# A change to a kernel

A Trainium2 kernel in raw Bass. Each change is traced through the code before it is run; then its result is given, and at the end why.

## The inputs

The reference program's inputs, by name, type and shape:

~~~text
L0_attn_x: float32 [1, 2048, 128]
L0_attn_time_decay: float32 [128, 1]
L0_attn_time_first: float32 [128, 1]
L0_attn_time_mix: float32 [1, 1, 128]
L0_attn_Wk: float32 [128, 128]
L0_attn_Wv: float32 [128, 128]
L0_attn_Wr: float32 [128, 128]
L0_attn_Wo: float32 [128, 128]
L0_ffn_Wg: float32 [128, 8]
L0_ffn_bg: float32 [8]
L0_ffn_W1: float32 [8, 128, 512]
L0_ffn_b1: float32 [8, 512]
L0_ffn_W2: float32 [8, 512, 128]
L0_ffn_b2: float32 [8, 128]
L0_ffn_Ws1: float32 [1, 128, 512]
L0_ffn_bs1: float32 [1, 512]
L0_ffn_Ws2: float32 [1, 512, 128]
L0_ffn_bs2: float32 [1, 128]
L0_c: float32 [1, 128]
L0_wmod: float32 [128, 768]
L1_attn_Wq: float32 [128, 128]
L1_attn_bq: float32 [128]
L1_attn_Wk: float32 [128, 128]
L1_attn_bk: float32 [128]
L1_attn_Wv: float32 [128, 128]
L1_attn_bv: float32 [128]
L1_ffn_router_w: float32 [8, 128]
L1_ffn_wg: float32 [8, 128, 512]
L1_ffn_wu: float32 [8, 128, 512]
L1_ffn_wd: float32 [8, 512, 128]
L1_c: float32 [1, 128]
L1_wmod: float32 [128, 768]
~~~

## The kernel

This version passes the check below. Parts that the changes do not touch are left out, as marked.

~~~python
from contextlib import ExitStack, contextmanager
import concourse.bass as bass
from concourse import mybir
F32 = mybir.dt.float32
BF16 = mybir.dt.bfloat16
I32 = mybir.dt.int32
ALU = mybir.AluOpType
ACT = mybir.ActivationFunctionType
AX = mybir.AxisListType
D = 128
NT = 2048
TB = 512
NB = NT // TB
NTILE = NT // 128
E = 8
F = 512
FC = F // 128
H = 16
DK = D // H
CAP = int(1.25 * NT / E)
LN_EPS = 1e-5
BIG = 3.0e38
QUAD = 4
NQ = H // QUAD
# ... lines 25 to 28 left out
ROUNDS = NBITS // ROUND_BITS
NCAND = 2 ** ROUND_BITS - 1
ST = -(-CAP // 128)
NO_SLOT = 2 * E * ST * 128
ROW = D + 2
XW = 256
XT = 2 * NT // XW + E - 1
XB = 4
# ... lines 37 to 41 left out
def blk(b, n=TB):
    return slice(b * n, (b + 1) * n)
def ln_tensor(pe, S, k, mean_ps, var_ps):
# ... lines 45 to 49 left out
    def variance(b):
# ... lines 51 to 53 left out
        for u in range(4):
            last = pe.matmul(var_ps[b % 2][:, u:u + 1], S.sq[:, b % 2, blk(u, 128)], S.mean_w[:, 0:1], start=True, stop=True)
        last.then_inc(S.ln_var, 1)
    def spread(b):
        pe.wait_ge(S.ln_inverse, 4 * k + b + 1)
        for u in range(4):
            last = pe.matmul(var_ps[b % 2][:, blk(u, 128)], S.inv_sd[:, 4 * b + u:4 * b + u + 1].to_broadcast([128, 128]),
# ... lines 61 to 114 left out
def stage_mix(nc, S, A):
    with ExitStack() as ctx:
        sb = lambda n, s, d=F32: ctx.enter_context(nc.sbuf_tensor(n, s, d))
        ps = lambda n: ctx.enter_context(nc.psum_tensor(n, [128, TB], F32))
# ... lines 119 to 136 left out
        k_ps, v_ps, r_ps, o_ps = ps("k_ps"), ps("v_ps"), ps("r_ps"), ps("o_ps")
        decay, first, one_m_tm = small[:, 0:1], small[:, 1:2], small[:, 2:3]
        silu_c, c_exp = small[:, 4:6], small[:, 6:8]
        sem = S.sem
# ... lines 141 to 146 left out
        def _(pool):
# ... lines 148 to 160 left out
        def _(sp):
# ... lines 162 to 177 left out
        def _(pe):
            pe.wait_ge(w_in, 32)
            pe.wait_ge(silu_done, 1)
            for layer in range(2):
                for j in range(6):
                    last = pe.matmul(o_ps[:, 6 * layer + j:6 * layer + j + 1], wmod[:, layer, blk(j, 128)],
# ... lines 184 to 199 left out
        def _(act):
# ... lines 201 to 208 left out
            for b in range(NB):
# ... lines 210 to 215 left out
                act.activation(r_exp[:, b % 2, :], r_ps[:, :], ACT.Exp, scale=-1.0).then_inc(kvr_read, 1)
        @block.vector
        def _(dve):
# ... lines 219 to 295 left out
def router_tensor(pe, S, logits_ps, router_w, h_done, done):
    for t in range(NTILE):
        pe.wait_ge(S.h_ready, h_done + t // (NTILE // NB) + 1)
        last = pe.matmul(logits_ps[:, blk(t, E)], h_tile(S, t), router_w, start=True, stop=True)
    last.then_inc(done, 1)
def top2_vector(dve, S, link, R, to_exp, exped):
# ... lines 302 to 309 left out
    def pick(src, top, hot):
# ... lines 311 to 324 left out
        self.rest = sb(f"rt{k}_rest", [128, NTILE, E])
# ... lines 326 to 329 left out
def stage_gelu_moe(nc, S, A):
    with ExitStack() as ctx:
        sb = lambda n, s, d=F32: ctx.enter_context(nc.sbuf_tensor(n, s, d))
        ps = lambda n: ctx.enter_context(nc.psum_tensor(n, [128, TB], F32))
# ... lines 334 to 348 left out
        slot = sb("slot0", [128, 2, NTILE], I32)
# ... lines 350 to 367 left out
        sem = S.sem
# ... lines 369 to 385 left out
        def _(sp):
# ... lines 387 to 400 left out
        def _(pe):
# ... lines 402 to 404 left out
            for b in range(NB):
                for u in range(4):
                    last = pe.transpose(hid_ps[b][:, blk(u, 128)], h_tile(S, 4 * b + u), S.ident)
                last.then_inc(h_turned, 1)
# ... lines 409 to 426 left out
            at = [0]
# ... lines 428 to 457 left out
            for t in range(XT):
# ... lines 459 to 462 left out
                for c in range(2):
                    last = pe.transpose(y_ps[2 + t % 2][:, blk(c, 128)], slot_rows[:, 2 * t + c, 0:D], S.ident)
                last.then_inc(x_turned, 1)
# ... lines 466 to 473 left out
            def back(i, k):
# ... lines 475 to 477 left out
                for c in range(2):
                    for f in range(FC):
                        last = pe.matmul(y_ps[p][:, blk(c, D)], hid[FC * p + f][:, blk(c, 128)],
                                         wx[k][:, F + f * D:F + (f + 1) * D], start=(f == 0), stop=(f == FC - 1))
                last.then_inc(y_ready, 1)
# ... lines 483 to 491 left out
            for b in range(NB):
                pe.wait_ge(S.y_in[b], 16)
                for u in range(4):
                    last = pe.transpose(hid_ps[b][:, blk(u, 128)], y_tok[:, 4 * b + u, :], S.ident)
                last.then_inc(y_turned, 1)
        @block.scalar
        def _(act):
            ln_scalar(act, S, 1, var_ps)
            act.wait_ge(to_exp, 1)
            act.activation(R.p[:, :, :], R.p[:, :, :], ACT.Exp).then_inc(exped, 1)
# ... lines 502 to 517 left out
            def tile(i, k):
                w, p = wx[k], k % 2
                for f in range(FC):
                    act.wait_ge(y_ready, i * XB + (k + 1))
                    act.wait_ge(hid_ready, i * (XB * FC) + (FC * k + f + 17))
                    act.activation(hid[FC * p + f][:, 0:XW], hid_ps[f][:, 0:XW], ACT.Gelu,
                                   bias=w[:, F + FC * D + f:F + FC * D + f + 1]).then_inc(gelu_done, 1)
# ... lines 525 to 530 left out
        def _(dve):
# ... lines 532 to 565 left out
            for k, hot in enumerate((R.rest, R.hot)):
                link(dve.tensor_tensor(R.p[:, :, :], hot[:, :, :], slot_ps.rearrange("p (e c) -> p c e", e=E), ALU.mult))
                link(dve.tensor_reduce(slot_f[:, k, :], R.p[:, :, :], AX.X, ALU.add))
                dve.tensor_copy(slot[:, k, :], slot_f[:, k, :]).then_inc(slot_ready, 1)
# ... lines 570 to 573 left out
            def scale(i, k, first):
# ... lines 575 to 578 left out
                at = i * (2 * XB) + 2 * k
                dve.tensor_copy(ids[p][:, :], slot_rows[:, bass.ds(at, 2), D + 1].bitcast(I32)).then_inc(scaled, 1)
# ... lines 581 to 604 left out
        def _(pool):
            for i in range(NQ):
                pool.memset(S.kop[:, 2 * i:2 * i + 2, :].bitcast(I32), TWO_BF16_ONES).then_inc(S.k_ones, 1)
            pool.wait_ge(S.k_ones, NQ)
            def gather_weights(p, rows):
                pool.indirect_dma_start(wx[p][:, :], None, A["wx0"], bass.IndirectOffsetOnAxis(rows, 0)).then_inc(wx_in[p], 16)
# ... lines 611 to 622 left out
            def tile(i, k, more):
                p = k % 2
                early(pool, i * XB + (k + 3))
                early(pool, i * (4 * XB) + (4 * k + 4))
                pool.wait_ge(S.dram_init, 64)
                pool.wait_ge(y_scaled, i * XB + (k + 3))
                pool.wait_ge(scaled, i * (4 * XB) + (4 * k + 4))
                for c in range(2):
                    pool.indirect_dma_start(A["y_sum0"], bass.IndirectOffsetOnAxis(ids[p][:, c:c + 1], 0), y_rows[p][:, c, :], None,
                                            compute_op=ALU.add).then_inc(added, 16)
                if more:
                    gather_weights(k, w_next[k][:, :])
                pool.wait_ge(added, i * (32 * XB) + 32 * (k + 1))
# ... lines 636 to 643 left out
KP = DK * len(Q_PARTS)
KM = KP + 3
VW = DK + 1
HEAD_B = 64
def stage_qkv(nc, S, A):
    with ExitStack() as ctx:
        sb = lambda n, s, d=F32: ctx.enter_context(nc.sbuf_tensor(n, s, d))
        ps = lambda n: ctx.enter_context(nc.psum_tensor(n, [128, TB], F32))
        wqkv = sb("wqkv", [128, 3, D])
        bvB = sb("bvB", [128, D])
        full = sb("qk_full", [128, 2, TB])
        parts = sb("parts_sb", [128, 2, 2, 3, TB], BF16)
        pick = sb("pick", [128, 2, 2, 3, HEAD_B + KP], BF16)
# ... lines 657 to 662 left out
        sem = S.sem
# ... lines 664 to 669 left out
        def _(sp):
            sp.dma_start(wqkv[:, :, :], A["wqkv"]).then_inc(w_in, 16)
            sp.dma_start(bvB[:, :], A["bv"].to_broadcast([128, D])).then_inc(w_in, 16)
            sp.dma_start(pick[:, :, :, :, :], A["pick"]).then_inc(pick_in, 16)
            sp.dma_start(one_col[:, :], A["one_col"]).then_inc(pick_in, 16)
            for b in range(NB):
                for j in range(2):
                    sp.wait_ge(part3, 2 * b + j + 1)
                    sp.dma_start(A["qk_parts"][j].rearrange("s d h t -> (d h) s t")[:, :, blk(b)],
                                 parts[:, b % 2, j, :, :]).then_inc(S.parts_out[b % 2], 16)
        @block.tensor
        def _(pe):
            ln_tensor(pe, S, 2, mean_ps, var_ps)
            pe.wait_ge(w_in, 32)
            def project(b):
# ... lines 685 to 692 left out
                for u in range(TB // 128):
                    last = pe.matmul(v_ps[b % 2][:, blk(u, 128)], h_tile(S, 4 * b + u), wqkv[:, 2, :], start=True, stop=True)
                last.then_inc(v_mm, 1)
            def place(b):
                for j in range(2):
                    pe.wait_ge(part3, 2 * b + j + 1)
                    for p in range(2):
# ... lines 700 to 702 left out
                        for s in range(3):
                            last = pe.matmul(pick_ps[n % 4][0:HEAD_B + KP, :], pick[:, j, p, s, :], parts[:, b % 2, j, s, :],
                                             start=(s == 0), stop=(s == 2))
                        last.then_inc(picked, 1)
# ... lines 707 to 717 left out
        def _(act):
            ln_scalar(act, S, 2, var_ps)
            act.wait_ge(S.k_ones, NQ)
            def place(b):
                for j, op in enumerate((S.qop, S.kop)):
                    for p in range(2):
                        n = 4 * b + 2 * j + p
                        act.wait_ge(picked, n + 1)
                        rows = slice(0, HEAD_B + KP)
                        if j == 0:
                            act.activation(op[rows, p, blk(b)], pick_ps[n % 4][rows, :], ACT.Copy).then_inc(placed, 1)
                        else:
                            act.activation(op[rows, p, blk(b)], pick_ps[n % 4][rows, :], ACT.Identity,
                                           bias=one_col[rows, :]).then_inc(placed, 1)
            for b in range(NB):
                for j in range(2):
                    n = 2 * b + j
                    act.wait_ge(full_done, n + 1)
                    if b >= 2:
                        act.wait_ge(S.parts_out[b % 2], 32 * (b // 2))
                        act.wait_ge(picked, 4 * (b - 1))
                    act.activation(parts[:, b % 2, j, 0, :], full[:, j, :], ACT.Copy).then_inc(part1, 1)
                for j in range(2):
                    n = 2 * b + j
                    act.wait_ge(rest_done, n + 1)
                    act.activation(parts[:, b % 2, j, 1, :], full[:, j, :], ACT.Copy).then_inc(part2, 1)
# ... lines 744 to 747 left out
        def _(dve):
# ... lines 749 to 752 left out
            for b in range(NB):
                for j in range(2):
# ... lines 755 to 758 left out
                    x = full[:, n % 2, :]
                    dve.tensor_scalar(x, qk_ps[j][:, :], S.cols[:, BQ + j:BQ + j + 1], None, ALU.add).then_inc(full_done, 1)
                dve.wait_ge(v_mm, b + 1)
                dve.tensor_tensor(S.v_all[:, 4 * b:4 * b + 4, :, 0:DK],
                                  v_ps[b % 2][:, :].rearrange("p (t h d) -> p t h d", t=4, d=DK),
                                  bvB[:, :].rearrange("p (h d) -> p h d", d=DK).unsqueeze(1).to_broadcast([128, 4, H, DK]),
                                  ALU.add).then_inc(v_done, 1)
                for j in range(2):
                    n = 2 * b + j
                    x = full[:, n % 2, :]
                    dve.wait_ge(part1, n + 1)
                    dve.tensor_tensor(x, x, parts[:, b % 2, j, 0, :], ALU.subtract).then_inc(rest_done, 1)
                for j in range(2):
                    n = 2 * b + j
# ... lines 773 to 796 stand in the diff
TURNS[len(CHUNKS)] = NU - 1
# ... lines 798 to 828 stand in the diff
def stage_attention(nc, S, A):
    with ExitStack() as ctx:
        sb = lambda n, s, d=F32: ctx.enter_context(nc.sbuf_tensor(n, s, d))
# ... lines 832 to 844 stand in the diff
        sem = S.sem
        causal_in, o_zeroed = sem("causal_in"), sem("o_zeroed")
        ops_in = [None] + [sem(f"ops_in{i}") for i in range(1, NQ)]
# ... lines 848 to 862 stand in the diff
                sp.dma_start(A["max_rows"][u].rearrange("a s p (r q) -> (a s p r) q", q=128),
                             max_turned[:, u % 2, :]).then_inc(max_stored, 16)
# ... lines 865 to 871 stand in the diff
                for j in range(QUAD):
                    sp.dma_start(A["attn_sums"][QUAD * i + j, :, blk(g)], o_sb[32 * j:32 * j + VW, u % 2, :]).then_inc(o_out[u % 2], 16)
            def sums(u):
                g = UNITS[u][1]
                sp.wait_ge(o_out[0], 64 * (u // 2 + 1))
                sp.wait_ge(o_out[1], 64 * ((u + 1) // 2))
                sp.dma_start(num[:, blk(g)], A["attn_sums"][:, 0:DK, blk(g)]).then_inc(sums_in[g], 16)
                sp.dma_start(den[:, blk(g)], A["attn_sums"][:, DK:VW, blk(g)].to_broadcast([H, DK, TB])).then_inc(sums_in[g], 16)
            for kind, u in dma_order:
                if kind == 0:
# ... lines 882 to 926 stand in the diff
                        turn(TURNS[n])
                        pe.wait_ge(turn_done, TURNS[n] + 1)
# ... lines 929 to 995 stand in the diff
                    dve.wait_ge(chunk_done, n + 1)
# ... lines 997 to 1007 stand in the diff
                                              ALU.mult, ALU.mult))
                dve.tensor_tensor(S.xT[:, blk(g)], S.xT[:, blk(g)], num[:, blk(g)], ALU.add).then_inc(S.x_ready, 1)
            dve.wait_ge(S.x_ready, 4 * NB)
# ... lines 1011 to 1034 stand in the diff
                        src, row, count = A["qk_parts"][0, Q_PARTS[kind], :, heads, :], DK * kind, DK
                    else:
                        m = 9 - kind
                        src = A["qk_parts"][1, 0:m, :, heads, :].rearrange("s d h t -> (s d) h t")
                        row, count = (0, 24, 40)[kind - 6], m * DK
                    op = S.qop if kind < 6 else S.kop
                    at = HEAD_B * a + row
                    pool.dma_start(op[at:at + count, 2 * i:2 * i + 2, :], src).then_inc(ops_in[i], 16)
            def split_max(u):
                k = u % 2
                nm = neg_max[:, k, :, :, :].rearrange("q r p a -> q a p r")
                part = lambda s: max_parts[:, k, :, s, :, :]
                rest = max_rest[:, :, :, :].rearrange("q r p a -> q a p r")
                pool.wait_ge(neg_max_ready, u + 1)
                if u >= 2:
                    pool.wait_ge(turn_ready, u - 1)
                pool.tensor_copy(part(0), nm).then_inc(split, 1)
                pool.wait_ge(split, 3 * u + 1)
                pool.tensor_tensor(rest, nm, part(0), ALU.subtract).then_inc(split, 1)
                pool.wait_ge(split, 3 * u + 2)
# ... lines 1055 to 1067 stand in the diff
        ps = lambda n: ctx.enter_context(nc.psum_tensor(n, [128, TB], F32))
        R = Routing(sb, 1)
        wr = sb("wr1", [128, E])
        token_id = sb("token_id", [128, NTILE], I32)
        w_t = sb("w_t", [128, 128])
        reach = sb("reach", [128, NCAND, 128])
        reached = sb("reached", [128, NCAND])
        hit = sb("hit", [128, 128])
        tie = sb("tie", [128, 128])
        rank = sb("rank", [128, 128])
        count = sb("count", [128, NCAND])
        need = sb("need", [128, 1])
        step = sb("step", [128, 1])
# ... lines 1081 to 1085 left out
        slot = sb("slot", [128, 2, NTILE], I32)
# ... lines 1087 to 1108 left out
        sem = S.sem
        rw_in, logits_done, to_exp, exped = sem("rw_in1"), sem("logits1"), sem("to_exp1"), sem("exped1")
        h_turned, h_first, h_rows = sem("h_turned"), sem("h_first"), sem("h_rows")
        weights_ready, turned, slots_ready, slots_turned = sem("weights1"), sem("turned1"), sem("slots1"), sem("slots_turned")
# ... lines 1113 to 1128 left out
        def _(sp):
# ... lines 1130 to 1140 left out
            for i in range(E // 2):
                sp.dma_start(slot_rows[:, blk(i, 2 * ST), :],
                             A["slots"][blk(i, 2 * ST * 128), :].rearrange("(c p) w -> p c w", p=128)).then_inc(rows_in[i], 16)
# ... lines 1144 to 1158 left out
        def _(pe):
# ... lines 1160 to 1162 left out
            for b in range(NB):
                for u in range(4):
                    last = pe.transpose(four_ps[b][:, blk(u, 128)], h_tile(S, 4 * b + u), S.ident)
                last.then_inc(h_turned, 1)
            pe.wait_ge(weights_ready, 1)
            pe.transpose(turn_ps, R.gate[:, :, :].rearrange("p e c -> p (e c)"), S.ident).then_inc(turned, 1)
            def total(n, weights, width):
                pe.wait_ge(counted, n)
                pe.matmul(total_ps[:, 0:width], weights, count[:, 0:width], start=True, stop=True).then_inc(totalled, 1)
# ... lines 1172 to 1180 left out
            for e in range(E):
# ... lines 1182 to 1185 left out
                for c in range(ST):
                    last = pe.transpose(t_ps[e % 2][:, blk(c, 128)], slot_rows[:, ST * e + c, 0:D], S.ident)
                last.then_inc(x_turned, 1)
# ... lines 1189 to 1198 left out
            def back(i, p):
# ... lines 1200 to 1202 left out
                for c in range(ST):
                    n = min(128, CAP - 128 * c)
                    for f in range(FC):
                        last = pe.matmul(y_ps[p][0:n, blk(c, D)], gated[:, FC * p + f, 128 * c:128 * c + n], wd[p][:, f, :],
                                         start=(f == 0), stop=(f == FC - 1))
                last.then_inc(y_ready, 1)
# ... lines 1209 to 1218 left out
            for b in range(NB):
                pe.wait_ge(S.y_in[b], 32)
                for u in range(4):
                    last = pe.transpose(four_ps[b][:, blk(u, 128)], y_tok[:, 4 * b + u, :], S.ident)
                last.then_inc(y_turned, 1)
        @block.scalar
        def _(act):
            ln_scalar(act, S, 3, var_ps)
            act.wait_ge(to_exp, 1)
            act.activation(R.p[:, :, :], R.p[:, :, :], ACT.Exp).then_inc(exped, 1)
# ... lines 1229 to 1246 left out
        def _(dve):
# ... lines 1248 to 1269 left out
            dve.wait_ge(turned, 1)
# ... lines 1271 to 1304 left out
            dve.scalar_tensor_tensor(rank[:, :], rank[:, :], need[:, :], hit[:, :], ALU.add, ALU.mult).then_inc(slots_ready, 1)
            dve.wait_ge(slots_turned, 1)
            for k, hot in enumerate((R.rest, R.hot)):
                link(dve.tensor_tensor(R.p[:, :, :], hot[:, :, :], slot_ps.rearrange("p (e c) -> p c e", e=E), ALU.mult))
                link(dve.tensor_reduce(slot_f[:, k, :], R.p[:, :, :], AX.X, ALU.add))
                dve.tensor_scalar(slot[:, k, :], slot_f[:, k, :], float(NO_SLOT), None, ALU.add).then_inc(slot_ready, 1)
# ... lines 1311 to 1316 left out
            def scale(i, p, first):
# ... lines 1318 to 1320 left out
                at = i * (2 * ST) + p * ST
                dve.tensor_copy(ids[p][:, :], slot_rows[:, bass.ds(at, ST), D + 1].bitcast(I32)).then_inc(scaled, 1)
# ... lines 1323 to 1345 left out
        def _(pool):
# ... lines 1347 to 1367 left out
def build(nc, A):
    with ExitStack() as ctx:
        S = Shared()
        sb = lambda n, s, d=F32: ctx.enter_context(nc.sbuf_tensor(n, s, d))
        S.sem = lambda n: ctx.enter_context(nc.semaphore(n))
        S.xT = sb("xT_s", [128, NT])
        S.hT = sb("hT_s", [128, NT + 1])
        S.xc = sb("xc_s", [128, NT])
        S.sd = sb("sd_s", [128, NT])
        S.sq = sb("sq_s", [128, 2, TB])
        S.inv_sd = sb("inv_sd", [128, NTILE])
        S.cols = sb("cols_s", [128, 7])
        S.mod = sb("mod_s", [128, 12])
        S.eps_col = sb("eps_col", [128, 1])
        S.mean_w = sb("mean_w", [128, 128])
        S.consts = sb("consts_s", [128, A["consts"].shape[1]])
        S.ident = S.consts[:, 0:128]
        S.same_expert = S.consts[:, 128:256]
        S.earlier_tile = S.consts[:, 256:384]
        S.rev = S.consts[:, 384:392]
        at = 393 + ROUNDS
        S.earlier_expert, S.tile_sizes = S.consts[:, at:at + 128], S.consts[:, at + 128:at + 128 + E]
        at += 128 + E
        S.tile_numbers, S.row_number = S.consts[:, at:at + XT + XB], S.consts[:, at + XT + XB:at + XT + XB + 1]
        S.last_expert_row = S.consts[:, at + XT + XB + 1:at + XT + XB + 2]
        S.bits = sb("bits", [128, (ROUNDS + 1) * NCAND], I32)
        S.cols_in, S.const_in, S.eps_set = S.sem("cols_in"), S.sem("const_in"), S.sem("eps_set")
        S.dram_init = S.sem("dram_init")
        S.link_sem, S.linked = S.sem("link"), 0
        S.y_in = [S.sem(f"y_in{b}") for b in range(NB)]
        S.x_ready, S.h_ready = S.sem("x_ready"), S.sem("h_ready")
        S.ln_mean, S.ln_centered, S.ln_squared = S.sem("ln_mean"), S.sem("ln_centered"), S.sem("ln_squared")
        S.ln_var, S.ln_sd = S.sem("ln_var"), S.sem("ln_sd")
        S.ln_inverse, S.ln_spread = S.sem("ln_inverse"), S.sem("ln_spread")
        S.x_in = [S.sem(f"x_in{b}") for b in range(NB)]
        stage_mix(nc, S, A)
        S.kop = sb("kop", [128, NPAIR, NT], BF16)
        S.k_ones = S.sem("k_ones")
        stage_gelu_moe(nc, S, A)
        with ExitStack() as ctx34:
# ... lines 1408 to 1410 left out
            S.parts_out = [S.sem("parts_out0"), S.sem("parts_out1")]
# ... lines 1412 to 1414 left out
def kernel(**inputs):
# ... lines 1416 to 1422 left out
    cc = np.ascontiguousarray
# ... lines 1424 to 1426 left out
        np.eye(128, dtype=f32),
# ... lines 1428 to 1437 left out
    ], axis=1)
# ... lines 1439 to 1444 left out
    ], axis=2).reshape((E + 1) * 128, WX))
    arrays = {
# ... lines 1447 to 1458 left out
        "wr1": cc(g["L1_ffn_router_w"].T),
        "wg_1": g["L1_ffn_wg"],
        "wu_1": g["L1_ffn_wu"],
        "wd_1": cc(g["L1_ffn_wd"].reshape(E, FC, 128, D).transpose(0, 2, 1, 3).reshape(E, 128, FC * D)),
    }
    nc = _bacc.Bacc("TRN2", target_bir_lowering=False, num_devices=1)
    A = {n: nc.dram_tensor(f"in_{n}", a.shape, F32, kind="ExternalInput").ap() for n, a in arrays.items()}
    round_bits = np.arange(1, NCAND + 1)[None, :] << np.arange(NBITS - ROUND_BITS, -1, -ROUND_BITS)[:, None]
    int_arrays = {
        "bits": np.broadcast_to(np.append(round_bits.reshape(-1), [0] * NCAND).astype(np.int32), (128, (ROUNDS + 1) * NCAND)),
        "token_id": part[:, None] + 128 * np.arange(NTILE)[None, :],
        "empty_slots": np.where(np.arange(ROW)[None, :] == ROW - 1, NT + np.arange(ST * 128)[:, None], 0),
    }
    for n, a in int_arrays.items():
# ... lines 1473 to 1480 stand in the diff
            for a in range(2):
                for r, s in enumerate(rows):
                    for d in range(DK):
                        pick[d * H + 2 * p + a, j, p, s, HEAD_B * a + DK * r + d] = 1.0
    arrays["pick"] = pick
    A["pick"] = nc.dram_tensor("in_pick", pick.shape, BF16, kind="ExternalInput").ap()
    arrays["one_col"] = cc(((part % HEAD_B >= KP) & (part % HEAD_B < KM)).astype(f32)[:, None])
    A["one_col"] = nc.dram_tensor("in_one_col", (128, 1), F32, kind="ExternalInput").ap()
    A["slots0"] = nc.dram_tensor("slots0", (XT * XW, ROW), F32, kind="Internal").ap()
    A["y_sum0"] = nc.dram_tensor("y_sum0", (NT + ST * 128, D), F32, kind="Internal").ap()
    A["qk_parts"] = nc.dram_tensor("qk_parts", (2, 3, DK, H, NT), BF16, kind="Internal").ap()
    A["max_rows"] = nc.dram_tensor("max_rows", (NQ * NB, 2, 3, 2, TB), BF16, kind="Internal").ap()
    A["attn_sums"] = nc.dram_tensor("attn_sums", (H, VW, NT), F32, kind="Internal").ap()
    A["slots"] = nc.dram_tensor("slots", (E * ST * 128, ROW), F32, kind="Internal").ap()
    A["y_sum"] = nc.dram_tensor("y_sum", (NT + ST * 128, D), F32, kind="Internal").ap()
    A["out"] = nc.dram_tensor("out", (D, NT), F32, kind="ExternalOutput").ap()
    build(nc, A)
    r = _run(nc, [{f"in_{n}": a for n, a in arrays.items()}], core_ids=[0])
    return cc(r.results[0]["out"].T).reshape(1, NT, D)
~~~

## The check

Each version is built for the chip and then run in the instruction-level simulator with its race detector on. The run must end, and the outputs must be finite and agree with the reference within bounds. A version can fail by a data race, a semaphore race, a deadlock, NaN or inf, wrong values, a read of memory that it has not written, or a refusal by the build. The simulator fills memory that was never written with NaN and refuses most reads of bytes that still belong to an earlier tile. The race detector takes semaphore waits and drains, with what follows from them, as order. Queue order serves between TensorE's matmuls and transposes, except in the row-tile case below; on another engine it does not order a compute instruction's write after an earlier compute instruction's read, whatever the distance. It also counts as data races, when nothing orders them, two engines on one PSUM bank and 32-partition quadrant, reads included; two matmuls from different row tiles of one tiling mode into one bank and quadrant; and two Pool instructions in which different Q7 cores both read or both write the same 16 partitions, the cores being counted from each operand's start partition. A wait on an engine's compute instruction covers its earlier compute instructions. Most reads of SBUF or PSUM bytes last written under another tensor's name are refused, padding included.

## Change 1, to the kernel above

~~~diff
--- before.py
+++ after.py
@@ -773,24 +773,27 @@
                     dve.wait_ge(part2, n + 1)
                     dve.tensor_tensor(parts[:, b % 2, j, 2, :], full[:, n % 2, :], parts[:, b % 2, j, 1, :],
                                       ALU.subtract).then_inc(part3, 1)
-UNITS = [(i, g) for i in range(NQ - 1) for g in range(NB)] + [(NQ - 1, g) for g in reversed(range(NB))]
+UNITS = [(i, g) for g in reversed(range(NB)) for i in range(NQ)]
 NU = len(UNITS)
 TURN_DELAY = 3
-STEPS = [(u, kt, max(0, kt - 4 * g) * 128) for u, (i, g) in enumerate(UNITS) for kt in range(4 * g + 4)]
+HALVES = 2
+NPROBS = 3
+ROWS_AHEAD = 4
+STEPS = []
+for _u, (_i, _g) in enumerate(UNITS):
+    STEPS += [(_u, "full", _kt, 0) for _kt in range(4 * _g)] + [(_u, "diag", 4 * _g, 0)]
+    STEPS += [(_u, "rest", 4 * _g + _r, 128 * (_r + 1)) for _r in range(3)]
 NS = len(STEPS)
 FIRST_STEP = [min(s for s, x in enumerate(STEPS) if x[0] == u) for u in range(NU)]
 LAST_STEP = [max(s for s, x in enumerate(STEPS) if x[0] == u) for u in range(NU)]
-def unit_chunks(u):
-    g = UNITS[u][1]
-    out = []
-    for r in range(4):
-        out += [(u, r, (p,), c, TB * c, TB) for c in range(g) for p in range(2)]
-        width = 128 * (r + 1)
-        out += [(u, r, pairs, g, TB * g, width) for pairs in (((0, 1),) if width <= TB // 2 else ((0,), (1,)))]
-    return out
 CHUNKS, TURNS = [], {}
-for _u in range(NU):
-    _own = unit_chunks(_u)
+for _u, (_i, _g) in enumerate(UNITS):
+    _own = []
+    for _r in range(4):
+        _own += [(_u, "full", _r, (_p,), _c, TB) for _c in range(_g) for _p in range(2)]
+        if _r:
+            _own += [(_u, "rest", _r, _pairs, _g, 128 * _r) for _pairs in (((0, 1),) if _r < 3 else ((0,), (1,)))]
+    _own += [(_u, "diag", 0, (_p,), _g, TB) for _p in range(2)]
     if _u:
         TURNS[len(CHUNKS) + min(TURN_DELAY, len(_own))] = _u - 1
     CHUNKS += _own
@@ -798,31 +801,95 @@
 NCH = len(CHUNKS)
 LAST_CHUNK = [max(n for n, c in enumerate(CHUNKS) if c[0] == u) for u in range(NU)]
 TURN_AT = {u: n for n, u in TURNS.items()}
-MAX_LATENCY = 6000.0
-def chunks_before_steps():
-    start, t, turned = [], 0.0, {}
-    for n in range(NCH + 1):
-        if n in TURNS:
-            t += 300.0
-            turned[TURNS[n]] = t
-        if n < NCH:
-            start.append(t)
-            _, _, pairs, _, _, width = CHUNKS[n]
-            t += 2 * len(pairs) * width / 0.96 + 80.0
+def chunk_columns(n):
+    return 2 * len(CHUNKS[n][3]) * CHUNKS[n][5]
+def interleave():
+    seen, mask, tail, move, round_trip = 0.06, 0.55, 0.17, 0.1, 6.0
+    taken, drawn, given, used = [None] * NCH, [None] * (QUAD * NS), [None] * (2 * NS), [None] * (HALVES * NS)
+    copied, rows, turned, parts = [None] * NU, [None] * NU, [None] * NU, [None] * NU
+    dve, act, pe, at = 0.0, 0.0, 0.0, 0
+    act_work = []
+    for s, x in enumerate(STEPS):
+        act_work += [(True, QUAD * s + j) for j in range(QUAD)]
+        if s in FIRST_STEP and x[0]:
+            act_work.append((False, x[0] - 1))
+    act_work.append((False, NU - 1))
+    n, m, h = 0, 0, 0
+    slots, slot = [], [0, 0, 0]
+    while n <= NCH or m < 2 * NS or h < HALVES * NS:
+        while at < len(act_work):
+            is_exp, k = act_work[at]
+            if is_exp:
+                s = k // QUAD
+                before = used[HALVES * (s - NPROBS + 1) - 1] if s >= NPROBS else 0.0
+                if given[k // 2] is None or before is None:
+                    break
+                act = max(act, given[k // 2] + seen, before + seen) + (TB - STEPS[s][3]) * 0.83e-3 + 0.11
+                drawn[k] = act
+            else:
+                before = used[HALVES * (LAST_STEP[k] + 1) - 1]
+                if before is None:
+                    break
+                act = max(act, before + seen) + 0.6
+                copied[k] = act
+            at += 1
+        ready = {}
+        if n <= NCH:
+            free = taken[n - 2] + seen if n >= 2 else 0.0
+            turn = n in TURNS and turned[TURNS[n]] is None
+            if turn:
+                ready["turn"] = max(free, parts[TURNS[n]] + seen)
+            elif n < NCH:
+                ready["chunk"] = max(free, turned[TURNS[n]] + seen) if n in TURNS else free
+        if m < 2 * NS and rows[STEPS[m // 2][0]] is not None and (m == 0 or drawn[2 * m - 2] is not None):
+            ready["scores"] = max(rows[STEPS[m // 2][0]], drawn[2 * m - 2] + seen if m else 0.0)
+        if h < HALVES * NS and drawn[QUAD * (h // HALVES) + 3] is not None:
+            u = STEPS[h // HALVES][0]
+            first = h // HALVES == FIRST_STEP[u] and u
+            if not first or copied[u - 1] is not None:
+                ready["products"] = max(drawn[QUAD * (h // HALVES) + 3], copied[u - 1] if first else 0.0) + seen
+        now = [k for k in ready if ready[k] <= pe + 0.05]
+        if not now:
+            pick = min(ready, key=lambda k: ready[k])
+            pe = ready[pick]
+        elif "turn" in now:
+            pick = "turn"
+        elif "products" in now and dve > pe + 1.2 and act > pe + 0.8:
+            pick = "products"
+        elif "chunk" in now and ("scores" not in now or dve <= act):
+            pick = "chunk"
+        else:
+            pick = "scores" if "scores" in now else "products"
+        if pick == "turn":
+            u = TURNS[n]
+            pe += 0.2
+            dve = max(dve, pe + seen) + 0.27
+            turned[u], rows[u] = dve, dve + round_trip
+            if n == NCH:
+                n += 1
+        elif pick == "chunk":
+            pe += chunk_columns(n) * 0.21e-3 + 0.01 + (mask if CHUNKS[n][1] == "diag" else 0.0)
+            dve = max(dve, pe + tail + seen) + chunk_columns(n) * 1.04e-3 + 0.155
+            taken[n] = dve
             if n in LAST_CHUNK:
-                t += 250.0
-    counts, act, ends = [], 0.0, []
-    for s, (u, kt, off) in enumerate(STEPS):
-        if kt == 0:
-            act = max(act, turned[u] + MAX_LATENCY)
-        need = TURN_AT[u]
-        counts.append(max(need, sum(1 for x in start if x < act)))
-        act += QUAD * ((TB - off) / 1.4 + 160.0)
-        ends.append(act)
-    turned[NU] = 0.0
-    order = sorted([(turned[u], 0, u) for u in range(NU)]
-                   + [(max(ends[LAST_STEP[u]], turned[u + 1] + 1.0), 1, u) for u in range(NU)])
-    return counts, [(kind, u) for _, kind, u in order]
+                dve += 0.2
+                parts[LAST_CHUNK.index(n)] = dve + 1.0
+            n += 1
+            slot[2 if slot[1] else 0] = n
+        elif pick == "scores":
+            pe += (TB - STEPS[m // 2][3]) * 0.42e-3 + 0.01 + (mask if STEPS[m // 2][1] == "diag" else 0.0)
+            given[m] = pe + tail
+            slots.append((max(slot[0], slots[-1][2] if slots else 0), h, max(n, slot[2])))
+            slot = [n, 0, n]
+            m += 1
+        else:
+            pe += (TB - STEPS[h // HALVES][3]) / HALVES * 1.9e-3 + move
+            used[h] = pe + 0.1
+            h += 1
+            slot[1] = h
+    ends = [(max(used[HALVES * (LAST_STEP[u] + 1) - 1], rows[min(u + 1, NU - 1)] - round_trip + 0.01), 1, u) for u in range(NU)]
+    order = sorted([(rows[u] - round_trip, 0, u) for u in range(NU)] + ends)
+    return slots, [(kind, u) for _, kind, u in order]
 def early(eng, value):
     if not isinstance(value, int):
         eng.compute_val(value)
@@ -832,13 +899,14 @@
         ps = lambda n, s: ctx.enter_context(nc.psum_tensor(n, s, F32))
         num, den = S.sd, S.hT
         o_sb = S.xc[:, 0:2 * TB].rearrange("p (a t) -> p a t", a=2)
-        chunk_max = sb("chunk_max", [128, 2, 4, NB, 2, 2])
-        causal_t = sb("causal_t", [128, 3, 128], BF16)
+        chunk_max = sb("chunk_max", [128, 2, 4, NB + 1, 2, 2])
+        causal_t = sb("causal_t", [128, 2, 4, 128], BF16)
+        later, same = causal_t[:, 0, :, :], causal_t[:, 1, :, :]
         neg_max = sb("neg_max", [128, 2, 4, 2, 2])
         max_rest = sb("max_rest", [128, 4, 2, 2])
         max_parts = sb("max_parts", [128, 2, 2, 3, 2, 4], BF16)
         max_turned = sb("max_turned", [48, 2, 128], BF16)
-        probs = sb("probs", [128, 2, QUAD, TB])
+        probs = sb("probs", [128, NPROBS, QUAD, TB])
         max_ps = [ps(f"max{n}", [128, 2, TB]) for n in range(2)]
         st_ps = [ps(f"st{n}", [128, TB]) for n in range(3)]
         o_ps = ps("o_acc", [128, TB])
@@ -848,15 +916,15 @@
         scores_ready, chunk_done = sem("scores_ready"), sem("chunk_done")
         neg_max_ready, split, parts_ready = sem("neg_max"), sem("max_split"), sem("max_parts")
         turn_ready, turn_done, max_stored = sem("turn_ready"), sem("turn_done"), sem("max_stored")
-        max_rows_in = [sem("max_rows_in0"), sem("max_rows_in1")]
+        max_rows_in = [sem(f"max_rows_in{k}") for k in range(ROWS_AHEAD)]
         st_ready, st_free, probs_free = sem("st_ready"), sem("st_free"), sem("probs_free")
         o_free, o_out = sem("o_free"), [sem("o_out0"), sem("o_out1")]
         sums_in = [sem(f"sums_in{g}") for g in range(NB)]
         block = ctx.enter_context(nc.Block())
-        before, dma_order = chunks_before_steps()
+        slots, dma_order = interleave()
         @block.sync
         def _(sp):
-            sp.dma_start(causal_t[:, :, :], A["causal_t"]).then_inc(causal_in, 16)
+            sp.dma_start(causal_t[:, :, :, :], A["causal_t"]).then_inc(causal_in, 16)
             def max_rows(u):
                 i, g = UNITS[u]
                 sp.wait_ge(turn_done, u + 1)
@@ -865,7 +933,7 @@
                 sp.wait_ge(max_stored, 16 * (u + 1))
                 for a in range(2):
                     sp.dma_start(S.qop[HEAD_B * a + KP:HEAD_B * a + KM, 2 * i:2 * i + 2, blk(g)],
-                                 A["max_rows"][u, a]).then_inc(max_rows_in[u % 2], 16)
+                                 A["max_rows"][u, a]).then_inc(max_rows_in[u % ROWS_AHEAD], 16)
             def store(u):
                 i, g = UNITS[u]
                 sp.wait_ge(o_free, u + 1)
@@ -882,45 +950,46 @@
                     max_rows(u)
                 else:
                     store(u)
-                    if u >= NU - NB:
+                    if UNITS[u][0] == NQ - 1:
                         sums(u)
         @block.tensor
         def _(pe):
             pe.wait_ge(causal_in, 16)
-            pe.wait_ge(o_zeroed, 1)
+            pe.wait_ge(o_zeroed, 3)
             def rows(a):
                 return slice(HEAD_B * a, HEAD_B * a + KP)
             def rows_max(a):
                 return slice(HEAD_B * a, HEAD_B * a + KM)
+            loaded = set([0])
             def chunk(n):
-                u, r, pairs, c, key, width = CHUNKS[n]
+                u, kind, r, pairs, c, width = CHUNKS[n]
                 i, g = UNITS[u]
-                t = 4 * g + r
-                if g == 0 and 0 < i and r == 0:
-                    pe.wait_ge(ops_in[i], 18 * 16)
-                if i == NQ - 1 and g == NB - 1 and n == LAST_CHUNK[u - 1] + 1:
+                if i not in loaded:
+                    loaded.add(i)
                     pe.wait_ge(ops_in[i], 18 * 16)
                 if n >= 2:
                     pe.wait_ge(chunk_done, n - 1)
-                if n in TURNS and n >= 1:
-                    pe.wait_ge(chunk_done, n)
                 bank = max_ps[n % 2]
-                own = c == g
-                for k, p in enumerate(pairs):
+                if kind == "diag":
+                    for r in range(4):
+                        for a in range(2):
+                            pe.matmul(bank[:, a, blk(r, 128)], S.qop[rows(a), 2 * i + pairs[0], blk(4 * g + r, 128)],
+                                      S.kop[rows(a), 2 * i + pairs[0], blk(4 * g + r, 128)], start=(r == 0), stop=False)
                     for a in range(2):
-                        last = pe.matmul(bank[:, a, k * width:(k + 1) * width], S.qop[rows(a), 2 * i + p, blk(t, 128)],
-                                         S.kop[rows(a), 2 * i + p, key:key + width], start=(k == 0), stop=not own)
-                if own:
-                    for a in range(2):
-                        region = bank[:, a, 0:len(pairs) * width].rearrange("p (k w) -> p k w", w=width)[:, :, width - 128:width]
-                        last = pe.matmul(region, causal_t[:, 0, :], causal_t[:, 1:1 + len(pairs), :], start=False, stop=True)
+                        last = pe.matmul(bank[:, a, :], later[:, 0, :], same.rearrange("p r k -> p (r k)"), start=False, stop=True)
+                else:
+                    for k, p in enumerate(pairs):
+                        for a in range(2):
+                            last = pe.matmul(bank[:, a, k * width:(k + 1) * width], S.qop[rows(a), 2 * i + p, blk(4 * g + r, 128)],
+                                             S.kop[rows(a), 2 * i + p, TB * c:TB * c + width], start=(k == 0),
+                                             stop=(k == len(pairs) - 1))
                 last.then_inc(scores_ready, 1)
             def turn(u):
                 n = TURN_AT[u]
                 pe.wait_ge(parts_ready, u + 1)
                 pe.wait_ge(chunk_done, n - 1)
                 pe.matmul(max_ps[n % 2][0:48, 0, 0:128], max_parts[:, u % 2, :, :, :, :].rearrange("q a s p r -> q (a s p r)"),
-                          causal_t[:, 1, :], start=True, stop=True).then_inc(turn_ready, 1)
+                          same[:, 0, :], start=True, stop=True).then_inc(turn_ready, 1)
             def chunks(first, end):
                 for n in range(first, end):
                     if n in TURNS:
@@ -929,67 +998,83 @@
                     if n < NCH:
                         chunk(n)
             def scores(s, p):
-                u, kt, off = STEPS[s]
+                u, kind, kt, off = STEPS[s]
                 i, g = UNITS[u]
-                if kt == 0 and p == 0:
-                    pe.wait_ge(max_rows_in[u % 2], 32 * (u // 2 + 1))
+                if s == FIRST_STEP[u] and p == 0:
+                    pe.wait_ge(max_rows_in[u % ROWS_AHEAD], 32 * (u // ROWS_AHEAD + 1))
                 n = QUAD * s + 2 * p
                 if n >= 2:
                     pe.wait_ge(st_free, n - 1)
-                own = kt >= 4 * g
-                for a in range(2):
-                    last = pe.matmul(st_ps[(n + a) % 3][:, off:TB], S.kop[rows_max(a), 2 * i + p, blk(kt, 128)],
-                                     S.qop[rows_max(a), 2 * i + p, TB * g + off:TB * (g + 1)], start=True, stop=not own)
-                    if not own:
-                        last.then_inc(st_ready, 1)
-                if own:
+                banks = [st_ps[(n + a) % 3] for a in range(2)]
+                if kind == "diag":
+                    for r in range(4):
+                        for a in range(2):
+                            pe.matmul(banks[a][:, blk(r, 128)], S.kop[rows_max(a), 2 * i + p, blk(kt + r, 128)],
+                                      S.qop[rows_max(a), 2 * i + p, blk(kt + r, 128)], start=(r == 0), stop=False)
                     for a in range(2):
-                        pe.matmul(st_ps[(n + a) % 3][:, off:off + 128], causal_t[:, 1, :], causal_t[:, 0, :],
+                        pe.matmul(banks[a][:, :], same[:, 0, :], later.rearrange("p r q -> p (r q)"),
                                   start=False, stop=True).then_inc(st_ready, 1)
-            def products(s):
-                u, kt, off = STEPS[s]
+                else:
+                    for a in range(2):
+                        pe.matmul(banks[a][:, off:TB], S.kop[rows_max(a), 2 * i + p, blk(kt, 128)],
+                                  S.qop[rows_max(a), 2 * i + p, TB * g + off:TB * (g + 1)], start=True, stop=True).then_inc(st_ready, 1)
+            def products(h):
+                s, half = h // HALVES, h % HALVES
+                u, kind, kt, off = STEPS[s]
                 i, g = UNITS[u]
-                if kt == 0 and u:
-                    pe.wait_ge(o_free, u)
-                pe.wait_ge(st_free, QUAD * (s + 1))
-                for j in range(QUAD):
-                    last = pe.matmul(o_ps[32 * j:32 * j + VW, off:TB], S.v_all[:, kt, QUAD * i + j, :], probs[:, s % 2, j, off:TB],
-                                     start=(kt == 0), stop=(kt == 4 * g + 3))
+                first, end = s == FIRST_STEP[u], s == LAST_STEP[u]
+                if half == 0:
+                    if first and u:
+                        pe.wait_ge(o_free, u)
+                    pe.wait_ge(st_free, QUAD * (s + 1))
+                if kind == "diag":
+                    pieces = [(kt + r, 128 * r, 128 * (r + 1)) for r in (2 * half, 2 * half + 1)]
+                else:
+                    middle = (off + TB) // 2
+                    pieces = [(kt, (off, middle)[half], (middle, TB)[half])]
+                for k, (tile, start, stop) in enumerate(pieces):
+                    for j in range(QUAD):
+                        last = pe.matmul(o_ps[32 * j:32 * j + VW, start:stop], S.v_all[:, tile, QUAD * i + j, :],
+                                         probs[:, s % NPROBS, j, start:stop], start=(first and half == 0 and k == 0),
+                                         stop=(end and half == HALVES - 1))
                 last.then_inc(probs_free, 1)
-            at = 0
-            for s in range(NS):
-                end = max(at, before[s])
-                if s == 0 or STEPS[s][1] == 0:
-                    need = TURN_AT[STEPS[s][0]] + 1
-                    end = max(end, need)
-                half = (at + end) // 2
-                if STEPS[s][1] == 0:
-                    half = max(half, need)
-                chunks(at, half)
-                scores(s, 0)
-                chunks(half, end)
-                at = end
-                scores(s, 1)
-                if s:
-                    products(s - 1)
-            products(NS - 1)
+            at, made = 0, 0
+            for m, (to_1, products_to, to_2) in enumerate(slots):
+                s, p = m // 2, m % 2
+                to_1 = max(to_1, at)
+                chunks(at, to_1)
+                for h in range(made, products_to):
+                    products(h)
+                chunks(to_1, max(to_1, to_2))
+                at, made = max(to_1, to_2), max(made, products_to)
+                scores(s, p)
+            for h in range(made, HALVES * NS):
+                products(h)
         @block.vector
         def _(dve):
+            for k in range(2):
+                dve.memset(chunk_max[:, k, 0, 0, :, :], -BIG).then_inc(o_zeroed, 1)
             dve.memset(o_ps[:, :], 0.0).then_inc(o_zeroed, 1)
+            dve.wait_ge(o_zeroed, 3)
             def take_turn(u):
                 dve.wait_ge(turn_ready, u + 1)
                 if u >= 2:
                     dve.wait_ge(max_stored, 16 * (u - 1))
                 dve.tensor_copy(max_turned[:, u % 2, :], max_ps[TURN_AT[u] % 2][0:48, 0, 0:128]).then_inc(turn_done, 1)
-            for n, (u, r, pairs, c, key, width) in enumerate(CHUNKS):
+            for n, (u, kind, r, pairs, c, width) in enumerate(CHUNKS):
                 if n in TURNS:
                     take_turn(TURNS[n])
                 dve.wait_ge(scores_ready, n + 1)
-                bank = max_ps[n % 2]
-                if len(pairs) == 1:
-                    dve.tensor_reduce(chunk_max[:, u % 2, r, c, pairs[0], :], bank[:, :, 0:width], AX.X, ALU.max).then_inc(chunk_done, 1)
+                bank, p, own = max_ps[n % 2], pairs[0], chunk_max[:, u % 2, :, :, :, :]
+                if kind == "diag":
+                    dve.tensor_reduce(own[:, :, 1, p, :].rearrange("q r a -> q a r"),
+                                      bank[:, :, :].rearrange("q a (r w) -> q a r w", r=4), AX.X, ALU.max).then_inc(chunk_done, 1)
+                elif kind == "full":
+                    dve.tensor_reduce(own[:, r, 2 + c, p, :], bank[:, :, :], AX.X, ALU.max).then_inc(chunk_done, 1)
+                elif len(pairs) == 1:
+                    dve.tensor_reduce(own[:, r, 0, p, :], bank[:, :, 0:width], AX.X, ALU.max).then_inc(chunk_done, 1)
                 else:
-                    dve.tensor_reduce(chunk_max[:, u % 2, r, c, :, :].rearrange("q p a -> q a p"),
+                    dve.tensor_reduce(own[:, r, 0, :, :].rearrange("q p a -> q a p"),
                                       bank[:, :, 0:2 * width].rearrange("q a (p w) -> q a p w", p=2), AX.X, ALU.max).then_inc(chunk_done, 1)
                 if n in LAST_CHUNK:
                     g = UNITS[u][1]
@@ -997,11 +1082,11 @@
                     if u >= 2:
                         dve.wait_ge(parts_ready, u - 1)
                     dve.tensor_reduce(neg_max[:, u % 2, :, :, :].rearrange("q r p a -> q r (p a)"),
-                                      chunk_max[:, u % 2, :, 0:g + 1, :, :].rearrange("q r c p a -> q r (p a) c"), AX.X, ALU.max,
+                                      chunk_max[:, u % 2, :, 0:g + 2, :, :].rearrange("q r c p a -> q r (p a) c"), AX.X, ALU.max,
                                       negate=True).then_inc(neg_max_ready, 1)
             take_turn(NU - 1)
             link = make_link(dve, S)
-            for i, g in UNITS[NU - NB:]:
+            for g in reversed(range(NB)):
                 dve.wait_ge(sums_in[g], 32)
                 link(dve.reciprocal(den[:, blk(g)], den[:, blk(g)]))
                 link(dve.scalar_tensor_tensor(num[:, blk(g)], num[:, blk(g)], S.mod[:, 6 + GA:7 + GA], den[:, blk(g)],
@@ -1011,24 +1096,24 @@
         @block.scalar
         def _(act):
             def copy_sums(u):
-                act.wait_ge(probs_free, LAST_STEP[u] + 1)
+                act.wait_ge(probs_free, HALVES * (LAST_STEP[u] + 1))
                 if u >= 2:
                     act.wait_ge(o_out[u % 2], 64 * (u // 2))
                 act.activation(o_sb[:, u % 2, :], o_ps[:, :], ACT.Copy).then_inc(o_free, 1)
-            for s, (u, kt, off) in enumerate(STEPS):
-                if s >= 2:
-                    act.wait_ge(probs_free, s - 1)
+            for s, (u, kind, kt, off) in enumerate(STEPS):
+                if s >= NPROBS:
+                    act.wait_ge(probs_free, HALVES * (s - NPROBS + 1))
                 for j in range(QUAD):
                     n = QUAD * s + j
                     act.wait_ge(st_ready, n + 1)
-                    act.activation(probs[:, s % 2, j, off:TB], st_ps[n % 3][:, off:TB], ACT.Exp, scale=DK ** -0.5).then_inc(st_free, 1)
-                if kt == 0 and u:
+                    act.activation(probs[:, s % NPROBS, j, off:TB], st_ps[n % 3][:, off:TB], ACT.Exp, scale=DK ** -0.5).then_inc(st_free, 1)
+                if s == FIRST_STEP[u] and u:
                     copy_sums(u - 1)
             copy_sums(NU - 1)
         @block.gpsimd
         def _(pool):
-            def load_rows(i, first, end):
-                for n in range(first, end):
+            def load_rows(i):
+                for n in range(18):
                     a, kind = n // 9, n % 9
                     heads = slice(QUAD * i + a, QUAD * (i + 1), 2)
                     if kind < 6:
@@ -1055,13 +1140,12 @@
                 pool.tensor_copy(part(1), rest).then_inc(split, 1)
                 pool.wait_ge(split, 3 * u + 3)
                 pool.tensor_tensor(part(2), rest, part(1), ALU.subtract).then_inc(parts_ready, 1)
+            for k in range(2):
+                pool.wait_ge(S.parts_out[k], 64)
+            for i in range(1, NQ):
+                load_rows(i)
             for u in range(NU):
                 split_max(u)
-                if u == 0:
-                    for k in range(2):
-                        pool.wait_ge(S.parts_out[k], 64)
-                if u < 2 * (NQ - 1):
-                    load_rows(u // 2 + 1, 9 * (u % 2), 9 * (u % 2) + 9)
 def stage_swiglu_moe(nc, S, A):
     with ExitStack() as ctx:
         sb = lambda n, s, d=F32: ctx.enter_context(nc.sbuf_tensor(n, s, d))
@@ -1473,8 +1557,9 @@
         arrays[n] = cc(a.astype(np.int32))
         A[n] = nc.dram_tensor(f"in_{n}", a.shape, I32, kind="ExternalInput").ap()
     later_query = np.where(part[None, :] < part[:, None], -BIG, 0.0)
-    arrays["causal_t"] = cc(np.stack([later_query, np.eye(128), np.eye(128)], axis=1).astype(ml_dtypes.bfloat16))
-    A["causal_t"] = nc.dram_tensor("in_causal_t", (128, 3, 128), BF16, kind="ExternalInput").ap()
+    arrays["causal_t"] = cc(np.stack([np.tile(later_query[:, None, :], (1, 4, 1)), np.tile(np.eye(128)[:, None, :], (1, 4, 1))], axis=1)
+                            .astype(ml_dtypes.bfloat16))
+    A["causal_t"] = nc.dram_tensor("in_causal_t", (128, 2, 4, 128), BF16, kind="ExternalInput").ap()
     pick = np.zeros((128, 2, 2, 3, HEAD_B + KP), ml_dtypes.bfloat16)
     for j, rows in enumerate((Q_PARTS, K_PARTS)):
         for p in range(2):
~~~

### Trace

1. The hunks in the diff's order.
- `UNITS`: g descending, i inner, so u = 4*(3-g)+i.
- `STEPS`: kinds full, diag, rest. `CHUNKS`: kinds full, rest, diag.
- `interleave()` replaces `chunks_before_steps` and returns PE `slots` and the SP order.
- Buffers: `chunk_max` slot axis NB+1, `causal_t` [128,2,4,128], `probs` three deep.
- Semaphores: four `max_rows_in`, `o_zeroed` target 3, `probs_free` two per step.
- PE: new `chunk`, `scores`, `products`. DVE: memsets and reduce forms. ACT: new wait counts. Pool: all `load_rows` first. Host: new `causal_t`.

2. Coverage. For g=3, chunks are 24 full, 4 rest and 2 diag. Rest r takes keys `TB*c` to `TB*c+128*r`; diag takes tile 4g+r against itself. Steps are kt 0..11 full, one diag, and rests kt=12,13,14 with off 128, 256, 384. Every causal (key tile, query tile) pair appears once. For g=0 the first step is the diag.

3. Does the diag chunk accumulate rightly? `start=(r == 0)` clears the bits of the 2 KiB bank `bank[:, a, :]` on all quadrants. r=1..3 have start False onto clear bits in other columns, so they overwrite, as the Trainium skill's PSUM rules state. The mask adds sum_p later[p,q]*same[p,(r k)] = later[k,q], which is -BIG where q<k. Row tiles 0 and 64 write different banks (index a); the mask uses all 128 rows, another tiling mode. In `scores`, identity times `later` gives out[k,(r q)] = later[k,q], the same mask. All bf16.

4. Are all `chunk_max` bytes read written first? The read is slots 0:g+2. Slot 0 for r=1..3 comes from rest; for r=0 from the memset of both k; slot 1 from diag, all r and both p; slots 2..g+1 from full. `dve.wait_ge(o_zeroed, 3)` orders the memsets. Shapes: diag output [128,2,4] against input [128,2,4,128] reduced on X. Rest r=2 uses 2*256=512 columns, exactly one bank per a. Reuse by unit u+2: `take_turn(u)`, three chunks into u+1, waits on `turn_ready`, which follows `parts_ready`, which follows the reduce that read the slots.

5. The removed `pe.wait_ge(chunk_done, n)` at turns. `turn` waits for chunk_done n-1, freeing bank n%2 from chunk n-2. Then `pe.wait_ge(turn_done, TURNS[n] + 1)` precedes `chunk(n)`, and DVE's copy stands after its reduce of chunk n-1. The removed wait was implied.

6. `st_ps` rotation. n=2 uses banks 2 and 0 and waits st_free>=1; n=4 uses banks 1 and 2 and waits >=3, covering exps 1 and 2. The model requires `drawn[2*m-2]`, which matches n-1=2m-1.

7. `products`. g=3 first step: half 0 writes 0:256 with start True, clearing the bank in quadrant j; half 1 writes 256:512 with start False and overwrites. g=0 first step: 0:128 starts, 128:256 and half 1 overwrite. Later pieces add. Last step off=384 splits at 448; stop lands on 448:512 only, and `last_mm` has no effect on hardware. Exp s=3 waits probs_free>=2, both halves of step 0. `copy_sums(u)` waits 2*(LAST+1), and the next unit's half 0 waits `o_free`.

8. Can the PE order hang? Products enter a slot only when their exps are modelled, hence after their scores. They may move ahead of chunks, on which they do not depend. The model records a turn before `chunk(n)`, while the code issues it with `chunk(n)`. Could scores of unit u come before its real turn? Model rows arrive 6 us after the turn; the chunk is ready in a fraction of that, and dve stands still while each score pushes act past it, so `dve <= act` picks the chunk first. At n=NCH the turn makes n NCH+1, and the next slot's `max(n, slot[2])` carries it. That runs `turn(15)` before scores of unit 15, which need its rows.

9. SP order. `store(u)` is keyed after `max_rows(u+1)` by the +0.01, so the scores of unit u+1 that `o_free` needs can run. A later `max_rows(v)` behind that store blocks DVE only at `take_turn(v+2)`, by which point scores of u+1 <= v-1 are long issued, given the lag below. `sums(3)` waits o_out[0]>=128 and o_out[1]>=128: units 0,2 and 1,3. `sums(15)` waits 512 on both. `num` and `den` columns are touched by DVE only after `sums_in[g]`.

10. Can `max_rows_in[u % 4]` be met by unit u+4? That needs PE to issue turn(u+4) before scores of u. Chunk time per unit by the model's constants is about 36, 26, 16 and 7 us for g=3..0; exp time about 32, 23, 15 and 6.6. Units 0..3: scores lag little more than one unit. Carrying the backlog on, unit 10 starts its exps near chunk unit 12, and unit 11 near chunk unit 14. turn(14) and turn(15) come in unit 15 and at the end, roughly two units of slack. So SP's DMA for u+4 follows PE's wait for u through `turn_done`. This is estimated, not counted exactly.

11. Pool. parts_out>=64 each is 2 blocks x 2 x 16, all stores. `load_rows(1..3)` write pairs 2..7, rows below KP of each half, while unit 0 reads pairs 0 and 1. PE waits `ops_in[i]` at 18*16 on the first chunk of i; scores follow on the same queue. max_rows DMAs write rows KP..KM, which chunks do not read. split_max keeps its waits.

12. Space and operands. Growth is probs 8192, causal 1280, chunk_max 128 bytes. The visible attention total is near 152 KiB (xT, hT, xc, sd 32 KiB; kop and qop 64; v_all 17; this stage about 28), far below 208. PSUM is 4+3+1=8 banks as before. Two more semaphores are added; the full count lies in left-out lines.

13. Weighing. Masks, accumulation bits, counts and buffer reuse all close. The riskiest new access is the max rows DMA on a semaphore shared by units u and u+4, which rests on the generated schedule staying under four units ahead; `sp.wait_ge(turn_done, u + 1)` closes it with that lag. The forecast is that the version passes, the residual risk being a schedule-dependent semaphore race or hang.

Verdict before the run: it passes the check (chance of passing: 80 in 100).

### Result

The version passed the check. It also gave the right result on a Trainium2 chip.

## Why change 1 passed

A near version failed with a semaphore race:

~~~text
SemaphoreRace: PE (I-6029) waits for semaphore $202 max_rows_in1 >= 192, which can be met by SP (I-2399) (incremented it to 176), SP (I-2400) (incremented it to 192) and also by SP (I-2414) (incremented it to 208), SP (I-2415) (incremented it to 224): on hardware the wait may pass after either.
~~~

From that version to this one:

~~~diff
--- before.py
+++ after.py
@@ -779,4 +779,5 @@
 HALVES = 2
 NPROBS = 3
+ROWS_AHEAD = 4
 STEPS = []
 for _u, (_i, _g) in enumerate(UNITS):
@@ -916,5 +917,5 @@
         neg_max_ready, split, parts_ready = sem("neg_max"), sem("max_split"), sem("max_parts")
         turn_ready, turn_done, max_stored = sem("turn_ready"), sem("turn_done"), sem("max_stored")
-        max_rows_in = [sem("max_rows_in0"), sem("max_rows_in1")]
+        max_rows_in = [sem(f"max_rows_in{k}") for k in range(ROWS_AHEAD)]
         st_ready, st_free, probs_free = sem("st_ready"), sem("st_free"), sem("probs_free")
         o_free, o_out = sem("o_free"), [sem("o_out0"), sem("o_out1")]
@@ -933,5 +934,5 @@
                 for a in range(2):
                     sp.dma_start(S.qop[HEAD_B * a + KP:HEAD_B * a + KM, 2 * i:2 * i + 2, blk(g)],
-                                 A["max_rows"][u, a]).then_inc(max_rows_in[u % 2], 16)
+                                 A["max_rows"][u, a]).then_inc(max_rows_in[u % ROWS_AHEAD], 16)
             def store(u):
                 i, g = UNITS[u]
@@ -1001,5 +1002,5 @@
                 i, g = UNITS[u]
                 if s == FIRST_STEP[u] and p == 0:
-                    pe.wait_ge(max_rows_in[u % 2], 32 * (u // 2 + 1))
+                    pe.wait_ge(max_rows_in[u % ROWS_AHEAD], 32 * (u // ROWS_AHEAD + 1))
                 n = QUAD * s + 2 * p
                 if n >= 2:
~~~

The place most likely to break is PE's wait for the max rows. `sp.wait_ge(max_stored, 16 * (u + 1))` covers the store to `A["max_rows"]`, not the unit's two loads, which are issued after it. Nothing in `max_rows` waits for the two loads into `S.qop`, so a later unit's loads can be issued while PE has not yet passed its wait.

The near version counted in `max_rows_in[u % 2]`. The message's `>= 192` equals 32 * (11 // 2 + 1), so the waiter is unit 11. Increments to 176 and 192 are unit 11's loads; 208 and 224 are those of unit 13, the next odd unit. SP needs `turn_done` for unit 13, so turn 13 stood before the scores wait for unit 11 in PE's order.

With `ROWS_AHEAD` 4, unit 11 shares only with units 3, 7 and 15 and waits for 96. Unit 15's turn stands at `TURNS[len(CHUNKS)]`, after all chunks. The pass shows that no pair u, u+4 races on the generated schedule.

The deciding rule, from the message and the check: for a `>=` wait that counts DMA increments, as here, an increment that the wait does not count must be ordered after the wait or after the increments that it counts. The Trainium skill's DMA page gives the chip reason: two DMAs in flight on one semaphore can fill each other's count. The starting kernel's two semaphores were likely protected by its closer schedule. The near version on a chip: not run.

The trace in hindsight. Step 10 decided it: it asked whether unit u+4 can meet unit u's wait. Its lag, "unit 11 near chunk unit 14", fits the near message, since turn 13 is issued in unit 14.

Step 12 has a false number, "v_all 17": the printed indices give 16 tiles * 16 heads * 9 columns, 9216 bytes or 9 KiB at four bytes each. Its total "near 152 KiB" is too high as well: its listed terms, so corrected, come to about 133 KiB. The space conclusion is unaffected.

Steps 8, 9 and 10 rest on estimates of the generated order, not on a full run of `interleave()`; step 12 also rested on left-out lines. The result settles, for this schedule, the doubts about a hang, semaphore reuse and the semaphore total.

To carry over. When a new schedule lets one engine run further ahead of a DMA consumer, count how many later units' loads can be issued before the consumer's wait for a unit, and check that units sharing a semaphore are further apart than that, or that the later unit's increments are ordered after the earlier unit's.
